# A change to a kernel

A Trainium2 kernel in raw Bass. Each change is traced through the code before it is run; then its result is given, and at the end why.

## The inputs

From the reference program:

~~~python
kernel_name = 'mk_gnn_preln_d2_gnn_r8_2c0e8a'
~~~

The reference program's inputs, by name, type and shape:

~~~text
x: float32 [3750, 256]
src: int32 [63750]
dst: int32 [63750]
edge_type_8: int32 [63750]
L0_gnn_conv_weights: float32 [8, 4, 256, 64]
L0_gnn_attn_l: float32 [8, 4, 64]
L0_gnn_attn_r: float32 [8, 4, 64]
L0_gnn_h_bias: float32 [256]
L1_gnn_W_in: float32 [256, 256]
L1_gnn_b_in: float32 [256]
L1_gnn_W_agg: float32 [3, 256, 256]
L1_gnn_W_self: float32 [3, 256, 256]
L1_gnn_b_hid: float32 [3, 256]
L1_gnn_W_out: float32 [256, 256]
L1_gnn_b_out: float32 [256]
~~~

## The kernel

This version passes the check below. Parts that the changes do not touch are left out, as marked.

~~~python
import concourse.bass as bass
from concourse import mybir
from collections import namedtuple
from contextlib import ExitStack, nullcontext
FP32 = mybir.dt.float32
BF16 = mybir.dt.bfloat16
F16 = mybir.dt.float16
I16 = mybir.dt.int16
U16 = mybir.dt.uint16
F32R = mybir.dt.float32r
I32 = mybir.dt.int32
ALU = mybir.AluOpType
ACT = mybir.ActivationFunctionType
AX = mybir.AxisListType
P = 128
N, E, F, R, H, D = 3750, 63750, 256, 8, 4, 64
LAYERS = 3
K2 = F // P
NBLK = (N + P - 1) // P
NC = 8
CW = 4 * P
NP = NC * CW
NTAB = (NBLK + 1) * P
RH = R * H
U, G = 12, 3
QT = 4
NQT = U // QT
UH = U * H
TB = U * G
ADDED = U
TURNS = -(-E // (P * TB))
TURNS_SORTED = -(-(E + ADDED * N) // (P * TB))
SUBS = TURNS * G
CT, CR = 7, 4
T = CT * P
NS = T // U
PADSRC = NBLK * P
FE = F + H
# ... lines 39 to 42 left out
WK, CQ = 16, 512
# ... lines 44 to 56 stand in the diff
ERB, CHB = 2, 3
# ... lines 58 to 61 left out
WLEN = 9604
Build = namedtuple("Build", "free pair evicted")
class Chain:
    def __init__(self, eng, sem, before=0):
        self.eng, self.sem, self.before, self.n = eng, sem, before, 0
    def link(self, ins):
        ins.then_inc(self.sem, 1)
        self.n += 1
        self.eng.wait_ge(self.sem, self.before + self.n)
def gnn_kernel(nc, x, src, dst, etype, conv_w, attn_l, attn_r, h_bias, w_in, b_in, w_agg, w_self,
               b_hid, w_out, b_out, out):
    ctx = ExitStack()
    with ctx:
# ... lines 75 to 77 left out
        def sb(name, shape, dt=FP32):
            return gat.enter_context(nc.sbuf_tensor(name, shape, dt))
# ... lines 80 to 83 left out
        def sem(name):
            names[name] = names.get(name, 0) + 1
            s = nc.alloc_semaphore(f"{name}_{names[name]}")
            phase_sems.append(s)
            return s
        passed = nc.alloc_semaphore("passed")
# ... lines 90 to 99 left out
        er_tab = dram("er_tab", [NTAB, RH])
# ... lines 101 to 105 left out
        dst_tab = dram("dst_tab", [CT, P, P], I16)
        pair_tab = dram("pair_tab", [CT, P, P, 2])
# ... lines 108 to 112 left out
        ones = kept("ones", [P, P])
        bh_c = kept("bh_c", [P, LAYERS, K2])
        flags_i = kept("flags_i", [1, 4], I32)
        PS = ctx.enter_context(nc.psum_tensor("PS", [P, 8, 512], FP32))
        work = sb("work", [P, WLEN])
        side = sb("side", [P, 4608])
        stg = sb("stg", [P, 9216])
        fidx_i = sb("fidx_i", [P, T + U], I32)
# ... lines 121 to 129 stand in the diff
        iota_c = sb("iota_c", [P, CQ], F16)
# ... lines 131 to 139 left out
        small = sb("small", [P, 64])
# ... lines 141 to 143 left out
        win_f = sb("win_f", [P, NTW])
        rel = sb("rel", [P, 8, DEPTH])
# ... lines 146 to 151 stand in the diff
        held = {}
        def turns_of(eng):
            return eng.value_load(turns_i[0:1, 0:1], min_val=TURNS, max_val=TURNS_SORTED)
# ... lines 155 to 161 stand in the diff
        def loaded(b):
            return 16 * sum(BLOCK_W[c] for c in range(b % 4, b + 1, 4))
        def load_pairs(sp, b):
            if b >= 4:
                sp.wait_ge(s_cl[b % 4], loaded(b - 4))
            edges = pair_tab.rearrange("c p j a -> (c p j) a")
            for k, at in enumerate(edge_starts(sp, FIRST_W[b], BLOCK_W[b])):
# ... lines 169 to 179 stand in the diff
            dve.wait_ge(s_cl[b % 4], loaded(b))
            dve.wait_ge(built.pair, first * DEPTH + 1)
            dve.tensor_tensor(rel[:, 0:many, :], pairs_in[:, first:first + many, :, 0],
# ... lines 183 to 206 stand in the diff
        def when(eng, flag):
# ... lines 208 to 218 left out
        def wait_past(eng, s, count):
            if not isinstance(count, int) or count > 0:
                eng.wait_ge(s, count)
# ... lines 222 to 230 left out
        key, dstm, srcr, typr = [hrow(i) for i in range(4)]
        raw = [hrow(4 + i).bitcast(I32) for i in range(4)]
        s_pad, s_rl, s_cv = sem("pads_set"), sem("rows_loaded"), sem("rows_converted")
        s_tail = sem("tails_set")
        whole, rest = divmod(E - 3 * P * P, P)
        attn = [side[:, 2048 * i:2048 * (i + 1)] for i in range(2)]
        with nc.Block() as block:
# ... lines 238 to 248 left out
            def _(pool):
# ... lines 250 to 252 left out
                pool.iota(lists_i[:, CQ:], pattern=[[P, NTW]], base=0, channel_multiplier=0).then_inc(s_io, 1)
# ... lines 254 to 259 stand in the diff
                pool.memset(dstloc[:, CR * P:T], -1.0).then_inc(s_tail, 1)
                at = 0
# ... lines 262 to 268 stand in the diff
                    dve.memset(buf[:, 3:CR, :], v).then_inc(s_pad, 1)
# ... lines 270 to 272 left out
# ... lines 273 to 278 stand in the diff
                c.link(dve.tensor_copy(win_f[:, :], lists_i[:, CQ:]))
# ... lines 280 to 283 left out
        base_r, last_r = stg[0:1, 0:T], stg[0:1, T:2 * T]
# ... lines 285 to 325 left out
        with nc.Block() as block:
            @block.vector
            def _(dve):
# ... lines 329 to 335 left out
                c.link(dve.tensor_tensor(stg[0:1, 2600:2600 + T - 1], last_r[0:1, 0:T - 1], base_r[0:1, 1:T],
# ... lines 337 to 342 stand in the diff
# ... lines 343 to 491 left out
        dst16 = stg[:, 8000:8000 + CR * P // 2].bitcast(I16).rearrange("p (c j) -> p c j", c=CR)
        def tile_tables(c0, c1, flag=None):
# ... lines 494 to 502 left out
            with nc.Block() as block:
                @block.vector
                def _(dve):
                    with when(dve, flag):
# ... lines 507 to 514 left out
                        c.link(dve.scalar_tensor_tensor(cut(colq), cut(colq), 1.0, cut(quarter), ALU.add, ALU.mult))
# ... lines 516 to 524 stand in the diff
                        e.link(dve.tensor_scalar(dsel[:, 1:NS], dsel[:, 1:NS], iota_p[:, :], None, ALU.is_equal))
                        for i, to in enumerate((typ_t, dstloc, fidx_i, code_t, col_t)):
# ... lines 527 to 532 left out
                            while at < c1 * P:
# ... lines 534 to 548 left out
                                at = end
# ... lines 550 to 557 stand in the diff
                            for c in range(c0, c1):
                                mm = pe.transpose(PS[:, i, (c - c0) * P:(c - c0 + 1) * P], fr[:, c, :], ident[:, :])
                            mm.then_inc(s_tt, 1)
                @block.gpsimd
                def _(pool):
                    with when(pool, flag):
# ... lines 564 to 568 left out
                        c.link(pool.tensor_tensor(m[:, :, 0, 1:P], k[:, :, 0:P - 1], k[:, :, 1:P], ALU.subtract))
# ... lines 570 to 580 stand in the diff
# ... lines 581 to 604 left out
        hi, lo, many, upto, none, over = [stg[0:1, 5200 + 256 * i:5200 + 256 * i + NTW] for i in range(6)]
# ... lines 606 to 743 left out
        s_bs, s_vr, s_sd, s_rs, s_hn, s_tp, s_ht, s_el, s_ee, s_et = [sem(x) for x in (
            "stats_done", "var_ready", "std_done", "rstd_done", "hn_ready", "hn_turned", "ht_ready",
            "el_ready", "el_kept", "el_stored")]
# ... lines 747 to 843 left out
# ... lines 844 to 851 stand in the diff
        fout = stg[:, 7936:7936 + 2 * 2 * FE].rearrange("p (s r f) -> p s r f", s=2, r=2)
# ... lines 853 to 857 left out
        BOUND = PS[:, 5:7, :]
        LAST = N - (NC - 1) * CW - P
# ... lines 860 to 866 stand in the diff
# ... lines 867 to 875 left out
        fac_x, fac = sb("fac_x", [1, 2 * H]), sb("fac", [1, 2 * H])
# ... lines 877 to 884 stand in the diff
        EXT = FE
# ... lines 886 to 899 stand in the diff
             "rows_summed", "rows_ready", "rows_stored")]
        def settle(eng, i):
            if not isinstance(i, int):
                eng.sem_inc(passed, 1)
        def num(i, j, per, plus):
            return i * (G * per) + (j * per + plus)
        def after(i, j, d):
# ... lines 907 to 912 stand in the diff
            return max(0, min(QT, TILES - s * U - q * QT))
        s_mk = [sem(f"masks_loaded{v}") for v in range(2)]
# ... lines 915 to 941 left out
        def walk(eng, step, part, begin, behind, finish):
# ... lines 943 to 948 left out
            with when(eng, 2):
# ... lines 950 to 956 left out
                part(NC)
# ... lines 958 to 963 stand in the diff
                def gather(s, sem_, idx):
                    pool.indirect_dma_start(
                        out=ring[:, s, 0:FE], out_offset=None, in_=feat_tab[:, :],
                        in_offset=bass.IndirectOffsetOnAxis(ap=idx, axis=0)).then_inc(sem_, 16)
                with when(pool, 3):
                    for s in range(SUBS):
                        i, j = at(s)
                        for q in range(NQT):
                            if s >= G:
                                pool.wait_ge(s_gat, num(i, j, NQT, q + 1 - (G - 1) * NQT))
                            for u in range(q * QT, q * QT + real_of(s, q)):
# ... lines 975 to 993 stand in the diff
                        q, slot = 4 * b + cc, cc % 2
# ... lines 995 to 1000 left out
                        act.activation(fout[:, slot, :, 0:F], PS[:, cc, :].rearrange("p (r f) -> p r f", r=2), ACT.Copy
                                       ).then_inc(s_fe, 1)
                        act.copy(fout[:, slot, :, F:FE],
                                 elr[:, b, 0, 2 * cc * H:(2 * cc + 2) * H].rearrange("p (r h) -> p r h", r=2)
                                 ).then_inc(s_fe, 1)
# ... lines 1006 to 1018 stand in the diff
                    act.activation(WEIGHT_PS, by_head(BACK_PS)[:, :, 0:QT].rearrange("p h t -> p t h"), ACT.Exp)
                    act.activation(tiles, by_head(BACK_PS).rearrange("p h t -> p t h"), ACT.Exp).then_inc(s_ex, 1)
                    act.activation(fac[:, 0:H], fac_x[:, 0:H], ACT.Exp).then_inc(s_fx, 1)
# ... lines 1022 to 1029 left out
                def index(i, j, q):
# ... lines 1031 to 1049 stand in the diff
                    if not last:
                        act.wait_ge(s_rs, num(i, j, 2, 2))
                        weigh(*nxt)
                    keep(i, j)
                    if not last:
                        act.wait_ge(s_ex, num(*nxt, 1, 2))
                        for half in range(2):
                            scale(*nxt, 1, half)
# ... lines 1058 to 1094 left out
                def finish():
# ... lines 1096 to 1100 left out
                    input_kept(NC - 1)
# ... lines 1102 to 1111 stand in the diff
                        scale(0, 0, 1, half)
                walk(act, step, part, begin, behind, finish)
                with when(act, 1):
                    with act.Fori(0, REAL) as w:
                        upto = pairs_of(act, w)[1]
                        act.wait_ge(again.free, upto + RING)
                        act.wait_ge(s_counts_stored, w * 16 + 16)
# ... lines 1119 to 1125 stand in the diff
                        q = 4 * b + cc
# ... lines 1127 to 1133 left out
                                           start=(k == 0), stop=(k == K2 - 1))
# ... lines 1135 to 1145 stand in the diff
                    pe.wait_ge(s_c1, num(i, j, 1, 1))
                    pe.wait_ge(s_ex, num(i, j, 1, 1))
# ... lines 1148 to 1173 left out
                def quarter_sum(i, j, q):
                    pe.wait_ge(s_oh, num(i, j, NQT, q + 1))
                    if q:
                        pe.wait_ge(s_sa, num(i, j, NQT - 1, q))
# ... lines 1178 to 1205 stand in the diff
                    if inside(*far):
                        er_of(*far)
                def turn_rows(d):
# ... lines 1209 to 1242 left out
                def finish():
# ... lines 1244 to 1249 stand in the diff
                    turn_ends(0, 0)
                    turn_carries(0, 0).then_inc(s_cd, 1)
                    turn_back(0, 0)
# ... lines 1253 to 1259 stand in the diff
                        first, upto = pairs_of(pe, w)
# ... lines 1261 to 1268 left out
                        pe.wait_ge(again.evicted, w + 2)
                        pe.wait_ge(s_rest_taken, w + 2)
                        pe.sem_inc(passed, 1)
# ... lines 1272 to 1283 stand in the diff
                for s in (s_er, s_sel, s_ex, s_grp):
                    dve.sem_inc(s, 1)
                dve.sem_inc(s_ev, G)
                dve.sem_inc(s_in, 1)
                w = 0
                for b in range(NBLK):
                    many = BLOCK_W[b]
                    shift_codes(dve, b)
# ... lines 1292 to 1301 stand in the diff
                        tmask[:, :, :], typ_t[:, tiles_of(i, j, 0, U)].unsqueeze(2).to_broadcast([P, U, R]),
                        iota_w[:, 0:R].unsqueeze(1).to_broadcast([P, U, R]), ALU.is_equal))
                    dve.wait_ge(s_er, num(i, j, 1, 2))
# ... lines 1305 to 1375 left out
                def scale(i, j):
                    dve.wait_ge(s_ex, num(i, j, 1, 2))
                    tiles = slice(j * U, j * U + QT)
                    rows = ring[:, tiles, 0:F].rearrange("p u (h d) -> p u h d", h=H)
# ... lines 1380 to 1386 stand in the diff
                        score(*nxt)
                    onehots(i, j, NQT - 1)
                    if not last:
# ... lines 1390 to 1406 stand in the diff
# ... lines 1407 to 1422 left out
# ... lines 1423 to 1430 stand in the diff
# ... lines 1431 to 1437 left out
                def finish():
# ... lines 1439 to 1444 stand in the diff
                    with dve.Fori(0, REAL) as w:
# ... lines 1446 to 1454 left out
                        dve.wait_ge(again.evicted, w + 2)
                        dve.wait_ge(s_rest_stored, w * 16 + 16)
                        dve.tensor_tensor(counts[:, 1, :], PS[:, BBS[0], :], counts[:, 0, :], ALU.subtract
# ... lines 1458 to 1464 stand in the diff
# ... lines 1465 to 1471 left out
# ... lines 1472 to 1477 stand in the diff
# ... lines 1478 to 1492 left out
                def base_of(i, j):
                    sp.load([base_held], base_i[0:1, bass.ds(num(i, j, 1, 0), 1)])
                    return sp.snap(base_held, min_val=0, max_val=N - 1)
# ... lines 1496 to 1507 stand in the diff
                    rows = mask_tab.rearrange("c p n -> (c p) n")
# ... lines 1509 to 1542 left out
                sp.wait_ge(s_fm, 4 * NBLK)
                for to, w in ((win, w_in), (wout, w_out)):
                    sp.dma_start(to, w.rearrange("(k p) n -> p k n", p=P)).then_inc(s_w, 16)
# ... lines 1546 to 1555 stand in the diff
                    load_dst(*at(3))
                    for s in range(SUBS):
# ... lines 1558 to 1564 left out
# ... lines 1565 to 1570 stand in the diff
# ... lines 1571 to 1577 left out
# ... lines 1578 to 1588 stand in the diff
# ... lines 1589 to 1591 left out
# ... lines 1592 to 1598 stand in the diff
                    sp.wait_ge(s_stored[k], 16 * ((NREAL + KEPT_W - 1 - k) // KEPT_W))
                with when(sp, 1):
                    sp.sem_inc(s_counts_stored, 16)
# ... lines 1602 to 1613 left out
        PARTS = NBLK // KB
# ... lines 1615 to 1629 left out
        SUMS = lambda ug, n: PS[:, 2 * (ug % 3):2 * (ug % 3) + 2, 0:n]
# ... lines 1631 to 1962 left out
~~~

## The check

Each version is built for the chip and then run in the instruction-level simulator with its race detector on. The run must end, and the outputs must be finite and agree with the reference within bounds. A version can fail by a data race, a semaphore race, a deadlock, NaN or inf, wrong values, a read of memory that it has not written, or a refusal by the build. The simulator fills memory that was never written with NaN and refuses most reads of bytes that still belong to an earlier tile.

## Change 1, to the kernel above

~~~diff
--- before.py
+++ after.py
@@ -44,13 +44,22 @@
 NQ = P // WK
 NREAL = -(-N // WK)
 NTW = NBLK * P // WK
-BLOCK_W = [NREAL * (b + 1) // NBLK - NREAL * b // NBLK for b in range(NBLK)]
+STEP_W = [2 if 1 <= s < SUBS - 1 else 0 for s in range(SUBS)]
+EARLY_W = NREAL - sum(STEP_W)
+BLOCK_W = [EARLY_W * (b + 1) // NBLK - EARLY_W * b // NBLK for b in range(NBLK)]
+STEP_FIRST = [EARLY_W + sum(STEP_W[0:s]) for s in range(SUBS + 1)]
+LOT_W = 5
+LATE_LOTS = [(w, min(LOT_W, NREAL - w)) for w in range(EARLY_W, NREAL, LOT_W)]
+NEAR = 32
+NGRP = U // 4
+ER_KEPT = SUBS * NGRP
 ROWS = NTW * WK
 TILES, TILES_SORTED = -(-E // P), -(-(E + ADDED * N) // (4 * P)) * 4
 DEPTH = 3
 RING = 8
 GRAIN = 32
 BBS = (4, 5, 6, 7)
+LATE_BBS = (4, 7)
 KEPT_W = 4
 EARLY = 10
 OUTS = (0, 1, 7)
@@ -121,9 +130,11 @@
         dstloc = sb("dstloc", [P, T], F16)
         typ_t = sb("typ_t", [P, T], F16)
         code_t, col_t = sb("code_t", [P, T]), sb("col_t", [P, T])
-        nodebase, nodeid, dsel = sb("nodebase", [P, NS]), sb("nodeid", [P, NS]), sb("dsel", [P, NS])
+        nodebase, dsel = sb("nodebase", [P, NS]), sb("dsel", [P, NS])
+        near_i = sb("near_i", [P, NGRP * (NS + 1)], I32)
+        iota_n = sb("iota_n", [P, 1])
         base_i = sb("base_i", [1, NS], I32)
-        idx_ring = sb("idx_ring", [P, TB], I32)
+        idx_ring = sb("idx_ring", [P, TB + G * NGRP], I32)
         io_i = sb("io_i", [P, P + 1], I32)
         iota_w = sb("iota_w", [P, P])
         iota_p = sb("iota_p", [P, 1])
@@ -146,6 +157,7 @@
         edge_i = sb("edge_i", [1, NTW], I32)
         lo_i = sb("lo_i", [1, NTW], I32)
         past_i = sb("past_i", [1, NTW + 1], I32)
+        pairs_in = sb("pairs_in", [P, NREAL, DEPTH, 2])
         code = side[:, 0:512].bitcast(F16).rearrange("p (s n) -> p s n", s=RING)
         other = side[:, 512:2560].bitcast(F16).rearrange("p (s n) -> p s n", s=RING)
         counts = side[:, 2560:3584].bitcast(F16).rearrange("p (s n) -> p s n", s=KEPT_W)
@@ -155,7 +167,7 @@
         starts_held = []
         def edge_starts(sp, first, many):
             if not starts_held:
-                starts_held.extend(sp.alloc_register(f"edges{k}") for k in range(max(BLOCK_W)))
+                starts_held.extend(sp.alloc_register(f"edges{k}") for k in range(max(LOT_W, *BLOCK_W)))
             regs = starts_held[0:many]
             sp.load(regs, edge_i[0:1, bass.ds(first, many)])
             return [sp.snap(r, min_val=0, max_val=T * P - DEPTH * P) for r in regs]
@@ -169,11 +181,17 @@
                 sp.dma_start(pairs_in[:, FIRST_W[b] + k, :, :].rearrange("p t a -> p (t a)"),
                              edges[bass.ds(at, DEPTH * P), :].rearrange("(p t) a -> p (t a)", t=DEPTH)
                              ).then_inc(s_cl[b % 4], 16)
+        def load_late_pairs(sp, lot):
+            edges = pair_tab.rearrange("c p j a -> (c p j) a")
+            first, many = LATE_LOTS[lot]
+            for k, at in enumerate(edge_starts(sp, first, many)):
+                sp.dma_start(pairs_in[:, first + k, :, :].rearrange("p t a -> p (t a)"),
+                             edges[bass.ds(at, DEPTH * P), :].rearrange("(p t) a -> p (t a)", t=DEPTH)
+                             ).then_inc(s_lp, 16)
         built = Build(*[nc.alloc_semaphore(a) for a in ("pair_free", "pair_ready", "window_evicted")])
-        s_rel = nc.alloc_semaphore("codes_shifted")
+        s_rel, s_lp = nc.alloc_semaphore("codes_shifted"), nc.alloc_semaphore("late_pairs_loaded")
         s_cl = [nc.alloc_semaphore(f"pairs_loaded{i}") for i in range(4)]
         FIRST_W = [sum(BLOCK_W[0:b]) for b in range(NBLK + 1)]
-        pairs_in = work[:, 8192:8192 + NREAL * DEPTH * 2].rearrange("p (w t a) -> p w t a", w=NREAL, t=DEPTH)
         s_stored = [nc.alloc_semaphore(f"window_stored{i}") for i in range(KEPT_W)]
         def shift_codes(dve, b):
             first, many = FIRST_W[b], BLOCK_W[b]
@@ -183,24 +201,34 @@
                               win_f[:, first:first + many].unsqueeze(2).to_broadcast([P, many, DEPTH]), ALU.subtract
                               ).then_inc(s_rel, 1)
             dve.wait_ge(s_rel, b + 1)
+        def shift_late_codes(dve):
+            many = NREAL - EARLY_W
+            dve.wait_ge(s_lp, 16 * many)
+            dve.tensor_tensor(pairs_in[:, EARLY_W:NREAL, :, 0], pairs_in[:, EARLY_W:NREAL, :, 0],
+                              win_f[:, EARLY_W:NREAL].unsqueeze(2).to_broadcast([P, many, DEPTH]), ALU.subtract
+                              ).then_inc(s_rel, 1)
+            dve.wait_ge(s_rel, NBLK + 1)
+        def bank_of(w):
+            return BBS[w % len(BBS)] if w < EARLY_W else LATE_BBS[w % len(LATE_BBS)]
         def window_dve(dve, w, k):
             dve.wait_ge(built.free, w * DEPTH + DEPTH)
             for j in range(DEPTH):
                 s = (w * DEPTH + j) % RING
-                dve.tensor_scalar(code[:, s, :], iota_c[:, 0:P], rel[:, k, j:j + 1], None, ALU.is_equal)
+                key_of = rel[:, k, j:j + 1] if w < EARLY_W else pairs_in[:, w, j, 0:1]
+                dve.tensor_scalar(code[:, s, :], iota_c[:, 0:P], key_of, None, ALU.is_equal)
                 dve.tensor_scalar(other[:, s, :], iota_c[:, :], pairs_in[:, w, j, 1:2], None, ALU.is_equal
                                   ).then_inc(built.pair, 1)
         def window_pe(pe, w):
-            wait_past(pe, built.evicted, w + 1 - len(BBS))
+            wait_past(pe, built.evicted, w + 1 - len(BBS if w < EARLY_W else LATE_BBS))
             for j in range(DEPTH):
                 s = (w * DEPTH + j) % RING
                 pe.wait_ge(built.pair, w * DEPTH + (j + 2))
-                pe.matmul(PS[:, BBS[w % len(BBS)], :], code[:, s, :], other[:, s, :], start=(j == 0), stop=(j == DEPTH - 1)
+                pe.matmul(PS[:, bank_of(w), :], code[:, s, :], other[:, s, :], start=(j == 0), stop=(j == DEPTH - 1)
                           ).then_inc(built.free, 1)
         def window_act(act, w):
             act.wait_ge(built.free, w * DEPTH + (DEPTH + RING))
             wait_past(act, s_stored[w % KEPT_W], w // KEPT_W * 16)
-            act.activation(counts[:, w % KEPT_W, :], PS[:, BBS[w % len(BBS)], :], ACT.Copy).then_inc(built.evicted, 1)
+            act.activation(counts[:, w % KEPT_W, :], PS[:, bank_of(w), :], ACT.Copy).then_inc(built.evicted, 1)
         def window_sp(sp, w):
             sp.wait_ge(built.evicted, w + 1)
             sp.dma_start(a_tab[w * P:(w + 1) * P, :], counts[:, w % KEPT_W, :]).then_inc(s_stored[w % KEPT_W], 16)
@@ -254,6 +282,7 @@
                 for a, v in zip((key, dstm, srcr, typr), (N - 1, -1, PADSRC, 0)):
                     pool.memset(a[:, CR:CT, :], float(v)).then_inc(s_tail, 1)
                 pool.memset(fidx_i[:, CR * P:T + U], 0).then_inc(s_tail, 1)
+                pool.memset(near_i[:, NGRP * NS:], 0).then_inc(s_tail, 1)
                 pool.memset(col_t[:, CR * P:T], -1.0).then_inc(s_tail, 1)
                 pool.memset(code_t[:, CR * P:T], 0.0).then_inc(s_tail, 1)
                 pool.memset(typ_t[:, CR * P:T], 0.0).then_inc(s_tail, 1)
@@ -262,7 +291,7 @@
                 for c, end in enumerate(CHUNK_END):
                     pool.memset(thr[0:1, at:end + 1], float(c * CW)).then_inc(s_tail, 1)
                     at = end + 1
-                pool.wait_ge(s_tail, 9 + NC)
+                pool.wait_ge(s_tail, 10 + NC)
             @block.vector
             def _(dve):
                 for v, buf in zip((N - 1, -1, PADSRC, 0), raw):
@@ -273,6 +302,9 @@
                 dve.wait_ge(s_io, 2)
                 c.link(dve.tensor_copy(iota_w[:, :], io_i[:, 0:P]))
                 c.link(dve.tensor_copy(iota_p[:, :], io_i[:, P:P + 1]))
+                for j in range(4):
+                    c.link(dve.tensor_scalar(iota_n[NEAR * j:NEAR * (j + 1), :], iota_p[NEAR * j:NEAR * (j + 1), :],
+                                             -float(NEAR * j), None, ALU.add))
                 c.link(dve.tensor_scalar(ident[:, :], iota_w[:, :], iota_p[:, :], None, ALU.is_equal))
                 dve.wait_ge(s_io, 4)
                 c.link(dve.tensor_copy(iota_c[:, :], lists_i[:, 0:CQ]))
@@ -337,6 +369,11 @@
                                          ALU.is_gt))
                 c.link(dve.tensor_reduce(small[0:1, 24:25], stg[0:1, 2600:2600 + T - 1], AX.X, ALU.add))
                 c.link(dve.tensor_tensor(small[0:1, 24:25], small[0:1, 23:24], small[0:1, 24:25], ALU.add))
+                wide = stg[0:1, 2600:2600 + T]
+                c.link(dve.tensor_tensor(wide, last_r[0:1, 0:T], base_r[0:1, 0:T], ALU.subtract))
+                c.link(dve.tensor_scalar(wide, wide, float(NEAR - 1), None, ALU.is_gt))
+                c.link(dve.tensor_reduce(small[0:1, 22:23], wide, AX.X, ALU.add))
+                c.link(dve.tensor_tensor(small[0:1, 24:25], small[0:1, 22:23], small[0:1, 24:25], ALU.add))
                 late = stg[0:1, 3800:3800 + SUBS]
                 c.link(dve.tensor_tensor(late, base_r[0:1, 0:SUBS * U:U], thr[0:1, :], ALU.is_lt))
                 c.link(dve.tensor_reduce(small[0:1, 31:32], late, AX.X, ALU.add))
@@ -516,9 +553,14 @@
                         c.link(dve.tensor_scalar(cut(colq), cut(colq), 1.0, None, ALU.subtract))
                         e = Chain(dve, s_te)
                         dve.wait_ge(s_bb, 1)
-                        pb = PS[:, 6, 0:NS]
-                        e.link(dve.tensor_copy(nodebase[:, :], pb))
-                        e.link(dve.tensor_scalar(nodeid[:, :], nodebase[:, :], iota_p[:, :], None, ALU.add))
+                        pb = PS[:, 5:7, :].rearrange("p a n -> p (a n)")
+                        e.link(dve.tensor_copy(nodebase[:, :], pb[:, 0:NS * U:U]))
+                        for j in range(4):
+                            own = slice(NEAR * j, NEAR * (j + 1))
+                            e.link(dve.tensor_scalar(
+                                near_i[own, 0:NGRP * NS].rearrange("p (s g) -> p s g", g=NGRP),
+                                pb[own, 0:NS * U].rearrange("p (s j g) -> p s j g", s=NS, j=4)[:, :, j, :],
+                                iota_n[own, :], None, ALU.add))
                         e.link(dve.tensor_copy(base_i[:, :], base_r[0:1, 0:NS * U:U]))
                         e.link(dve.memset(dsel[:, 0:1], 0.0))
                         e.link(dve.tensor_tensor(dsel[:, 1:NS], nodebase[:, 1:NS], nodebase[:, 0:NS - 1], ALU.subtract))
@@ -550,8 +592,9 @@
                 @block.tensor
                 def _(pe):
                     with when(pe, flag):
-                        pe.matmul(PS[:, 6, 0:NS], ones[0:1, :], base_r[0:1, 0:NS * U:U],
-                                  start=True, stop=True).then_inc(s_bb, 1)
+                        pe.matmul(PS[:, 5, :], ones[0:1, :], base_r[0:1, 0:512], start=True, stop=True)
+                        pe.matmul(PS[:, 6, 0:T - 512], ones[0:1, :], base_r[0:1, 512:T], start=True, stop=True
+                                  ).then_inc(s_bb, 1)
                         for i, fr in enumerate(turned):
                             if i >= 2:
                                 pe.wait_ge(s_f, (1, 5, 9)[i - 2])
@@ -570,11 +613,13 @@
                         c.link(pool.tensor_tensor(m[:, :, 1, :], k[:, :, 0:1].to_broadcast([P, nc_, P]), k, ALU.subtract))
                         c.link(pool.tensor_tensor(m[:, :, 2, :], k, k[:, :, P - 1:P].to_broadcast([P, nc_, P]),
                                                   ALU.subtract))
-                        c.link(pool.tensor_copy(dst16[:, 0:nc_, :], cut(dstm)))
+                        c.link(pool.tensor_tensor(k, cut(dstm), cut(key)[:, :, 0:1].to_broadcast([P, nc_, P]),
+                                                  ALU.subtract))
+                        c.link(pool.tensor_copy(dst16[:, 0:nc_, :], k))
                 @block.sync
                 def _(sp):
                     with when(sp, flag):
-                        sp.wait_ge(s_mk, 6)
+                        sp.wait_ge(s_mk, 7)
                         sp.dma_start(mask_tab[c0:c1, :, :].rearrange("c p n -> p c n"),
                                      mk_all[:, 0:nc_, :, :].rearrange("p c m j -> p c (m j)")).then_inc(s_ms, 16)
                         sp.dma_start(dst_tab[c0:c1, :, :].rearrange("c p j -> p c j"), dst16[:, 0:nc_, :]
@@ -844,8 +889,9 @@
         wse = wbuf[:, 2560:4096].rearrange("p (l k n) -> p l k n", l=LAYERS, k=K2)
         ring = work[:, 0:TB * RW].rearrange("p (s f) -> p s f", s=TB)
         onehot = stg[:, 0:U * P].rearrange("p (s n) -> p s n", s=U)
-        onehotT = stg[:, U * P:2 * U * P]
-        dst_b = stg[:, 3072:3072 + U * P // 2].bitcast(I16)
+        onehotT = stg[:, U * P:U * P + NGRP * P]
+        er_win = stg[:, 2048:2048 + NGRP * P].rearrange("p (g n) -> p g n", g=NGRP)
+        dst_b = stg[:, 3072:3072 + NGRP * P // 2].bitcast(I16)
         x_first, mid, h0, hn_b = [stg[:, 3840 + 1024 * i:4864 + 1024 * i] for i in range(4)]
         xb = [x_first, side[:, 3584:4608]]
         hin = stg[:, 7936:7936 + 4 * RW].rearrange("p (b f) -> p b f", b=4)
@@ -860,7 +906,7 @@
         hn = b4(hn_b)
         outs = sb("outs", [P, G, RW])
         dcol = sb("dcol", [P, G])
-        er_win = sb("er_win", [P, RH])
+        er_near = sb("er_near", [P, ER_KEPT, RH])
         er_sel = sb("er_sel", [P, G, UH])
         tmask = sb("tmask", [P, U, R])
         tsel = sb("tsel", [P, U, R, H])
@@ -877,8 +923,8 @@
         carried = sb("carried", [1, RW])
         pad_row = sb("pad_row", [1, FE])
         rden = sb("rden", [P, 4, H])
-        IOTA_PS = PS[:, 4, 0:P]
-        WEIGHT_PS = PS[:, 4, 2 * P:2 * P + QT * H].rearrange("p (t h) -> p t h", h=H)
+        IOTA_PS = PS[:, ERB, U * RH:U * RH + P]
+        WEIGHT_PS = PS[:, CHB, 488:488 + QT * H].rearrange("p (t h) -> p t h", h=H)
         V_PS, A_PS, F_PS = PS[0:UH, CHB, 0:P], PS[0:1, CHB, 128:128 + UH], PS[0:1, CHB, 176:176 + UH]
         CD_PS, BACK_PS, ROW_PS = PS[0:UH, CHB, 224:226], PS[:, CHB, 0:UH], PS[0:1, CHB, 226:226 + FE]
         by_head = lambda a: a.rearrange("p (h t) -> p h t", h=H)
@@ -886,14 +932,16 @@
         (s_fm, s_fe, s_hz, s_in, s_pr) = [nc.alloc_semaphore(a) for a in (
             "feat_summed", "feat_kept", "h_zeroed", "step_buffers_set", "pad_row_stored")]
         s_fs = [nc.alloc_semaphore(f"feat_stored{i}") for i in range(2)]
+        s_en = nc.alloc_semaphore("near_er_gathered")
+        s_eg = [nc.alloc_semaphore(f"step_er_gathered{j}") for j in range(G)]
         (s_ix, s_gat, s_sa, s_sd, s_oh, s_db, s_ew, s_oT, s_er, s_sel, s_c1, s_v, s_c2, s_r, s_c3, s_cd, s_c4,
-         s_bk, s_ex, s_fx, s_rs, s_grp, s_ev, s_hs, s_kc, s_kp, s_dc, s_ip, s_pd, s_ab) = [sem(a) for a in (
+         s_bk, s_ex, s_fx, s_rs, s_grp, s_ev, s_hs, s_kc, s_kp, s_dc, s_ip, s_pd) = [sem(a) for a in (
              "idx_ready", "quarter_summed", "quarters_scaled", "first_quarter_scaled", "onehots_ready", "dst_loaded",
              "er_window_loaded", "onehotT_ready", "er_ready", "er_selected", "scores_ready",
              "scores_turned", "rows_scanned", "ends_rowed", "carries_ready", "carries_turned", "shifted_ready",
              "shifted_turned", "weights_ready", "carry_factor_ready", "carried_ready", "group_summed", "group_kept",
              "group_stored", "chain_links", "select_links", "row_chosen",
-             "psum_constants_set", "pads_set", "distances_ready")]
+             "psum_constants_set", "pads_set")]
         (s_w, s_hl, s_sx, s_x1, s_xb, s_bs, s_vr, s_sd2, s_rs2, s_hn, s_t2, s_ht, s_wi, s_h0, s_t3, s_tb, s_st) = [sem(a) for a in (
              "weights_loaded", "h_loaded", "x1_stored", "x1_steps", "x1_biased", "stats_done", "var_ready",
              "std_done", "rstd_done", "hn_ready", "hn_turned", "ht_ready", "input_layer_summed", "h0_kept",
@@ -907,6 +955,10 @@
             return i + (j + d) // G, (j + d) % G
         def ahead(i, j):
             return after(i, j, 3 if isinstance(i, int) else 2)
+        def out_bank(i, j):
+            return OUTS[(i * G + j) % 2] if isinstance(i, int) else OUTS[j]
+        def near_slot(i, j):
+            return (i * G + j) * NGRP if isinstance(i, int) else j * NGRP
         def inside(i, j):
             return not isinstance(i, int) or i * G + j < SUBS
         def real_of(s, q):
@@ -958,6 +1010,12 @@
         with nc.Block() as block:
             @block.gpsimd
             def _(pool):
+                def gather_er(slot, sem_, idx):
+                    pool.indirect_dma_start(
+                        out=er_near[:, slot, :], out_offset=None, in_=er_tab[:, :],
+                        in_offset=bass.IndirectOffsetOnAxis(ap=idx, axis=0)).then_inc(sem_, 16)
+                for k in range(ER_KEPT):
+                    gather_er(k, s_en, near_i[:, k:k + 1])
                 for slot in range(2):
                     pool.wait_ge(s_fs[slot], 16 * 2 * NBLK)
                 pool.wait_ge(s_pr, 16)
@@ -975,19 +1033,28 @@
                                 gather(j * U + u, s_ga[j * NQT + q], fidx_i[:, s * U + u:s * U + u + 1])
                 with when(pool, 2):
                     n = turns_of(pool)
+                    pool.wait_ge(s_en, 16 * ER_KEPT)
+                    def er_gathers(i, j):
+                        for g in range(NGRP):
+                            gather_er(j * NGRP + g, s_eg[j], idx_ring[:, TB + j * NGRP + g:TB + j * NGRP + g + 1])
                     def gathers(i, j):
                         for q in range(NQT):
                             pool.wait_ge(s_ix, num(i, j, NQT, q + 1))
                             settle(pool, i)
+                            if q == 0:
+                                er_gathers(i, j)
                             for u in range(j * U + q * QT, j * U + (q + 1) * QT):
                                 gather(u, s_ga[j * NQT + q], idx_ring[:, u:u + 1])
                     with pool.Fori(0, n) as i:
                         for j in range(G):
                             gathers(i, j)
                     gathers(n, 0)
+                    pool.wait_ge(s_ix, num(n, 1, NQT, 1))
+                    pool.sem_inc(passed, 1)
+                    er_gathers(n, 1)
             @block.scalar
             def _(act):
-                act.wait_ge(s_in, 7)
+                act.wait_ge(s_in, 8)
                 w = 0
                 for b in range(NBLK):
                     for cc in range(4):
@@ -1006,13 +1073,6 @@
                         act.wait_ge(s_fe, 2 * q + 2)
                         act.dma_start(feat_tab[0:PADSRC * R, :].rearrange("(n r) f -> n r f", r=R)[
                             b * P:(b + 1) * P, 2 * cc:2 * cc + 2, :], fout[:, slot, :, :]).then_inc(s_fs[slot], 16)
-                def make_turned(i, j):
-                    act.wait_ge(s_db, num(i, j, 16, 16))
-                    act.wait_ge(s_er, num(i, j, 1, 1))
-                    act.activation(onehotT, dst_b, ACT.Abs, scale=-1.0, bias=nodeid[:, bass.ds(num(i, j, 1, 0), 1)]
-                                   ).then_inc(s_ab, 1)
-                    act.wait_ge(s_ab, num(i, j, 1, 1))
-                    act.activation(onehotT, onehotT, ACT.Relu, scale=-1.0, bias=1.0).then_inc(s_oT, 1)
                 def weigh(i, j):
                     tiles = ring[:, j * U:(j + 1) * U, F:FE]
                     act.wait_ge(s_bk, num(i, j, 1, 1))
@@ -1031,19 +1091,22 @@
                     act.wait_ge(s_gat, num(i, j, NQT, q + 1 + NQT))
                     act.sem_inc(passed, 1)
                     t = (j * NQT + q) * QT
+                    if q == 0:
+                        act.copy(idx_ring[:, TB + j * NGRP:TB + (j + 1) * NGRP],
+                                 near_i[:, bass.ds(num(i, j, NGRP, G * NGRP), NGRP)])
                     act.copy(idx_ring[:, t:t + QT], fidx_i[:, bass.ds(num(i, j, U, G * U + q * QT), QT)]).then_inc(s_ix, 1)
                 def keep(i, j):
                     act.wait_ge(s_grp, num(i, j, 1, 2))
                     act.wait_ge(s_hs, num(i, j, 16, 16))
-                    act.activation(outs[:, j, 0:EXT], PS[:, OUTS[j], 0:EXT], ACT.Copy).then_inc(s_ev, 1)
+                    act.activation(outs[:, j, 0:EXT], PS[:, out_bank(i, j), 0:EXT], ACT.Copy).then_inc(s_ev, 1)
                 def step(i, j, last=False):
-                    nxt, far = after(i, j, 1), ahead(i, j)
+                    nxt = after(i, j, 1)
                     for half in range(2):
                         scale(i, j, 2, half)
-                    if inside(*far):
-                        make_turned(*far)
                     if isinstance(i, int):
                         between(i * G + j)
+                        for w in range(*STEP_FIRST[i * G + j:i * G + j + 2]):
+                            window_act(act, w)
                     else:
                         for q in range(NQT):
                             index(i, j, q)
@@ -1102,10 +1165,11 @@
                     rows_kept(NC - 1)
                 def begin(dynamic):
                     if dynamic:
+                        act.copy(idx_ring[:, TB:TB + G * NGRP], near_i[:, 0:G * NGRP])
                         for q in range(G * NQT):
                             act.copy(idx_ring[:, q * QT:(q + 1) * QT], fidx_i[:, q * QT:(q + 1) * QT]).then_inc(s_ix, 1)
-                    for v in range(2 if dynamic else 3):
-                        make_turned(0, v)
+                        for w in range(EARLY_W, NREAL):
+                            window_act(act, w)
                     weigh(0, 0)
                     act.wait_ge(s_ex, 2)
                     for half in range(2):
@@ -1119,7 +1183,7 @@
                         act.activation(counts[:, 0, :], PS[:, BBS[0], :], ACT.Copy).then_inc(again.evicted, 1)
             @block.tensor
             def _(pe):
-                pe.wait_ge(s_in, 7)
+                pe.wait_ge(s_in, 8)
                 w = 0
                 for b in range(NBLK):
                     for cc in range(4):
@@ -1135,11 +1199,12 @@
                         mm.then_inc(s_fm, 1)
                 def er_of(i, j):
                     pe.wait_ge(s_oT, num(i, j, 1, 1))
-                    pe.wait_ge(s_ew, num(i, j, 16, 16))
+                    pe.wait_ge(s_ew, num(i, j, 64, 64))
                     pe.wait_ge(s_sel, num(i, j, 1, 1))
                     settle(pe, i)
-                    for u in range(U):
-                        mm = pe.matmul(PS[:, ERB, u * RH:(u + 1) * RH], onehotT[:, u * P:(u + 1) * P], er_win[:, :],
+                    found = PS[:, ERB, 0:U * RH].rearrange("p (j g n) -> p g j n", j=4, g=NGRP)
+                    for g in range(NGRP):
+                        mm = pe.matmul(found[:, g, :, :], onehotT[:, g * P:(g + 1) * P], er_win[:, g, :],
                                        start=True, stop=True)
                     mm.then_inc(s_er, 1)
                 def turn_scores(i, j):
@@ -1178,28 +1243,33 @@
                     else:
                         pe.wait_ge(s_sd, num(i, j, 1, 1))
                     if q == 0:
-                        pe.wait_ge(s_ev, num(i, j, 1, 1))
+                        pe.wait_ge(s_ev, num(i, j, 1, 2 if isinstance(i, int) else 1))
                         settle(pe, i)
                     for u in range(QT):
                         t = q * QT + u
-                        mm = pe.matmul(PS[:, OUTS[j], 0:EXT], onehot[:, t, :], ring[:, j * U + t, 0:EXT],
+                        mm = pe.matmul(PS[:, out_bank(i, j), 0:EXT], onehot[:, t, :], ring[:, j * U + t, 0:EXT],
                                        start=(t == 0), stop=(t == U - 1), skip_group_check=True)
                     mm.then_inc(s_gat, 1)
                 def step(i, j, last=False):
                     nxt, far = after(i, j, 1), ahead(i, j)
                     if not last:
                         turn_scores(*nxt)
+                    late = range(*STEP_FIRST[i * G + j:i * G + j + 2]) if isinstance(i, int) else ()
                     quarter_sum(i, j, 0)
+                    for w in late[0:1]:
+                        window_pe(pe, w)
                     if not last:
                         turn_ends(*nxt)
                     quarter_sum(i, j, 1)
+                    for w in late[1:]:
+                        window_pe(pe, w)
                     if not last:
                         turn_carries(*nxt)
                     old_row(i, j)
                     quarter_sum(i, j, 2)
                     pe.wait_ge(s_rs, num(i, j, 2, 2))
                     settle(pe, i)
-                    pe.matmul(PS[0:1, OUTS[j], 0:EXT], ones[0:1, 0:1], carried[:, 0:EXT], start=False, stop=True,
+                    pe.matmul(PS[0:1, out_bank(i, j), 0:EXT], ones[0:1, 0:1], carried[:, 0:EXT], start=False, stop=True,
                               skip_group_check=True).then_inc(s_grp, 1)
                     if not last:
                         turn_back(*nxt)
@@ -1244,6 +1314,10 @@
                     part(NC - 1)
                     part(NC)
                 def begin(dynamic):
+                    if dynamic:
+                        for w in range(EARLY_W, NREAL):
+                            window_pe(pe, w)
+                        pe.wait_ge(built.evicted, NREAL)
                     er_of(0, 0)
                     er_of(0, 1)
                     turn_scores(0, 0)
@@ -1253,7 +1327,7 @@
                     if not dynamic:
                         er_of(0, 2)
                 pe.wait_ge(s_fe, 2 * 4 * NBLK)
-                pe.wait_ge(built.evicted, NREAL)
+                pe.wait_ge(built.evicted, EARLY_W)
                 walk(pe, step, part, begin, behind, finish)
                 with when(pe, 1):
                     with pe.Fori(0, REAL) as w:
@@ -1272,12 +1346,13 @@
             @block.vector
             def _(dve):
                 dve.memset(outs[:, :, :], 0.0).then_inc(s_in, 1)
+                dve.memset(er_win[:, :, :], 0.0).then_inc(s_in, 1)
                 dve.memset(pad_row[:, 0:F], 0.0).then_inc(s_in, 1)
                 dve.memset(pad_row[:, F:FE], -BIG).then_inc(s_in, 1)
                 dve.memset(a_row[:, :], -BIG).then_inc(s_in, 1)
                 dve.memset(d_row[:, :], -BIG).then_inc(s_in, 1)
                 dve.memset(fac[:, :], 1.0).then_inc(s_in, 1)
-                dve.wait_ge(s_in, 6)
+                dve.wait_ge(s_in, 7)
                 dve.sem_inc(built.free, RING)
                 dve.sem_inc(built.pair, 1)
                 dve.sem_inc(s_gat, NQT)
@@ -1292,10 +1367,22 @@
                     for k in range(many):
                         window_dve(dve, w + k, k)
                     w += many
-                dve.wait_ge(built.evicted, NREAL)
+                if EARLY_W < NREAL:
+                    shift_late_codes(dve)
+                dve.wait_ge(s_fe, 2 * 4 * NBLK)
                 dve.tensor_copy(IOTA_PS, iota_w[:, :]).then_inc(s_ip, 1)
                 dve.wait_ge(s_ip, 1)
                 tiles_of = lambda i, j, q, n: bass.ds(num(i, j, U, q * QT), n)
+                def make_turned(i, j):
+                    dve.wait_ge(s_db, num(i, j, 16, 16))
+                    dve.wait_ge(s_er, num(i, j, 1, 1))
+                    settle(dve, i)
+                    dve.tensor_scalar(onehotT, dst_b, iota_n[:, :], None, ALU.is_equal).then_inc(s_oT, 1)
+                def late_windows(s, part):
+                    if s < SUBS:
+                        first, end = STEP_FIRST[s:s + 2]
+                        for w in range(first, end)[part]:
+                            window_dve(dve, w, 0)
                 def select(i, j):
                     c = Chain(dve, s_kp, num(i, j, 2, 0))
                     c.link(dve.tensor_tensor(
@@ -1380,7 +1467,7 @@
                     dve.tensor_tensor(rows, rows, WEIGHT_PS.unsqueeze(3).to_broadcast([P, QT, H, D]), ALU.mult
                                       ).then_inc(s_sd, 1)
                 def step(i, j, last=False):
-                    nxt, then = after(i, j, 1), after(i, j, 2)
+                    nxt, then, far = after(i, j, 1), after(i, j, 2), ahead(i, j)
                     if not isinstance(i, int):
                         dve.tensor_copy(dcol[:, j:j + 1], dsel[:, bass.ds(num(i, j, 1, 0), 1)]).then_inc(s_dc, 1)
                     if not last:
@@ -1390,17 +1477,24 @@
                         scan(*nxt)
                     if isinstance(i, int) and inside(*then):
                         select(*then)
+                    if inside(*far) and isinstance(i, int):
+                        make_turned(*far)
                     if not last:
                         carry(*nxt)
                         onehots(*nxt, 0)
                         shift(*nxt, now=(i, j))
+                        if isinstance(i, int):
+                            late_windows(i * G + j + 1, slice(0, 1))
                     else:
                         dve.wait_ge(s_cd, num(*nxt, 1, 1))
                         bring(i, j)
                     if not last:
                         scale(*nxt)
                         onehots(*nxt, 1)
-                    if not isinstance(i, int):
+                    if isinstance(i, int):
+                        late_windows(i * G + j + 1, slice(1, None))
+                    else:
+                        make_turned(*far)
                         select(*then)
                 def part(c):
                     if c == NC:
@@ -1423,8 +1517,15 @@
                     dve.tensor_tensor(b4(xc), b4(xc), bout_b[:, :].unsqueeze(1).to_broadcast([P, 4, F]), ALU.add
                                       ).then_inc(s_xb, 1)
                 def begin(dynamic):
+                    if dynamic:
+                        for w in range(EARLY_W, NREAL):
+                            window_dve(dve, w, 0)
+                    for v in range(2):
+                        make_turned(0, v)
                     for v in range(2):
                         select(0, v)
+                    if not dynamic:
+                        make_turned(0, 2)
                     score(0, 0)
                     scan(0, 0)
                     carry(0, 0, first=True)
@@ -1439,6 +1540,7 @@
                     part(NC - 1)
                 walk(dve, step, part, begin, behind, finish)
                 with when(dve, 1):
+                    dve.wait_ge(built.evicted, NREAL)
                     dve.sem_inc(s_rest_taken, 1)
                     dve.sem_inc(again.free, RING)
                     dve.sem_inc(again.evicted, 1)
@@ -1458,7 +1560,7 @@
                                           ).then_inc(s_rest_taken, 1)
             @block.sync
             def _(sp):
-                sp.wait_ge(s_in, 7)
+                sp.wait_ge(s_in, 8)
                 sp.dma_start(feat_tab[PADSRC * R:PADSRC * R + 1, :], pad_row[:, :]).then_inc(s_pr, 16)
                 def load_x(c):
                     xc = b4(xb[c % 2])
@@ -1472,6 +1574,10 @@
                 for b in range(NBLK):
                     if b + EARLY < NBLK:
                         load_pairs(sp, b + EARLY)
+                    else:
+                        for lot in range((b - NBLK + EARLY) * len(LATE_LOTS) // EARLY,
+                                         (b - NBLK + EARLY + 1) * len(LATE_LOTS) // EARLY):
+                            load_late_pairs(sp, lot)
                     for _ in range(BLOCK_W[b]):
                         window_sp(sp, w)
                         w += 1
@@ -1496,12 +1602,21 @@
                 def load_dst(i, j):
                     wait_past(sp, s_oT, num(i, j, 1, 0))
                     settle(sp, i)
-                    sp.dma_start(dst_b, dst_tab.rearrange("(o c) p j -> o (c p j)", o=1)[
-                        :, bass.ds(num(i, j, U * P, 0), U * P)].to_broadcast([P, U * P])).then_inc(s_db, 16)
-                def load_er(i, j):
+                    rows = dst_tab.rearrange("(o c) p j -> o (c p j)", o=1)[:, bass.ds(num(i, j, U * P, 0), U * P)]
+                    sp.dma_start(dst_b,
+                                 rows.rearrange("o (j e) -> (o j) e", j=4).unsqueeze(1).to_broadcast([4, NEAR, NGRP * P])
+                                 ).then_inc(s_db, 16)
+                def load_er(i, j, from_steps=False):
                     sp.wait_ge(s_er, num(i, j, 1, 1))
                     settle(sp, i)
-                    sp.dma_start(er_win[:, :], er_tab[bass.ds(base_of(i, j), P), :]).then_inc(s_ew, 16)
+                    if not isinstance(i, int) or from_steps:
+                        sp.wait_ge(s_eg[j], i * (16 * NGRP) + 16 * NGRP)
+                        settle(sp, i)
+                    slot = j * NGRP if from_steps else near_slot(i, j)
+                    for k in range(4):
+                        own = slice(NEAR * k, NEAR * (k + 1))
+                        sp.dma_start(er_win[own, :, RH * k:RH * (k + 1)], er_near[own, slot:slot + NGRP, :]
+                                     ).then_inc(s_ew, 16)
                 def load_masks(i, j, v, behind):
                     wait_past(sp, s_c4, num(i, j, 1, 1 - behind))
                     settle(sp, i)
@@ -1546,10 +1661,11 @@
                 for to, w in ((wag, w_agg), (wse, w_self)):
                     sp.dma_start(to.rearrange("p l k n -> p (l k) n"),
                                  w.rearrange("l (k p) n -> p (l k) n", p=P)).then_inc(s_w, 16)
-                for j in range(2):
-                    load_dst(0, j)
-                    load_er(0, j)
+                sp.wait_ge(s_en, 16 * ER_KEPT)
                 with when(sp, 3):
+                    for j in range(2):
+                        load_dst(0, j)
+                        load_er(0, j)
                     load_dst(*at(2))
                     load_er(*at(2))
                     load_masks(0, 1, 1, 2)
@@ -1565,6 +1681,8 @@
                         if s + 2 < SUBS:
                             load_masks(*at(s + 2), s % 2, 2)
                         store_group(i, j)
+                        for w in range(*STEP_FIRST[s:s + 2]):
+                            window_sp(sp, w)
                         if ended(s, 3) is not None:
                             store_x1(ended(s, 3))
                         if ended(s, 4) is not None:
@@ -1578,11 +1696,16 @@
                     finished()
                 with when(sp, 2):
                     n = turns_of(sp)
+                    for w in range(EARLY_W, NREAL):
+                        window_sp(sp, w)
+                    for j in range(2):
+                        load_dst(0, j)
+                        load_er(0, j, True)
                     load_masks(0, 1, 0, 1)
                     def turn(i):
                         for j in range(G):
                             load_dst(*after(i, j, 2))
-                            load_er(*after(i, j, 2))
+                            load_er(*after(i, j, 2), True)
                             load_masks(*after(i, j, 2), 0, 1)
                             store_group(i, j)
                     for c in range(NC):
@@ -1592,7 +1715,7 @@
                         reload(c)
                     store_part(NC)
                     finished()
-                    for s, per in ((s_mk[0], 16 * (H + 1)), (s_db, 16), (s_ew, 16)):
+                    for s, per in ((s_mk[0], 16 * (H + 1)), (s_db, 16), (s_ew, 64)):
                         sp.wait_ge(s, n * (G * per) + 2 * per)
                         sp.sem_inc(passed, 1)
                 for k in range(KEPT_W):
~~~

### Trace

1. Diff in order.
   - Constants: STEP_W, EARLY_W, LOT_W, NGRP, LATE_BBS.
   - Buffers: `nodeid` goes; `near_i`, `iota_n`, a longer `idx_ring`, and `pairs_in` out of `work`.
   - Late pair loads on `s_lp`; late codes, with banks 4 and 7 for late windows.
   - Setup: tail count 9 to 10, `iota_n`, the `wide` test.
   - Tables: `near_i` from PSUM banks 5 and 6; `dst16` becomes an offset; `s_mk` 6 to 7.
   - Step buffers: shorter `onehotT`, `er_win` in `stg`, `er_near`; IOTA_PS to bank 2, WEIGHT_PS to bank 3.
   - Pool gathers er rows (`s_en`, `s_eg`); `make_turned` moves ACT to DVE; `er_of` has 3 matmuls.
   - Static outputs use banks 0 and 1; late windows run inside steps; `s_in` 7 to 8; `s_ew` 16 to 64.

2. Constants. TURNS is 14, SUBS 42, NREAL 235. STEP_W sums to 40*2 = 80, so EARLY_W is 155; STEP_FIRST[1] = 155 and STEP_FIRST[41] = 235. LATE_LOTS has 16 lots over b = 20..29. `s_lp` reaches 16*80 = 1280, which `shift_late_codes` waits for in full. `s_rel` goes to 31 = NBLK + 1. Agreed.

3. Can late windows block? Window 155 on DVE in step 0 waits `built.free` 468; 8 preset plus 465 early matmuls give 473. Window 156 needs 471, met. Window 157 in step 1 needs 474, so one matmul of 155. PE issues 155 in step 1 after `quarter_sum(i, j, 0)`, before `turn_carries(*nxt)`, and DVE reaches 157 after `shift`. ACT's `window_act(155)` waits 476, which is 468 matmuls, all of 155. PE 157 waits evicted 156, given by ACT in step 1. Last: step 40 runs 233 and 234; DVE built them in step 39. No cycle in the printed lines.

4. Banks of late windows. 155 goes to bank 7, 156 to bank 4; `built.evicted` at least EARLY_W precedes the walk. Static `out_bank` uses 0 and 1 only. `quarter_sum` for step s waits `s_ev` s+2; 3 are preset, so s-1 evictions, covering step s-2, the earlier user of that bank. Dynamic mode uses bank 7 for outputs, after `pe.wait_ge(built.evicted, NREAL)`. Closed.

5. `counts` slots: `window_act` waits `s_stored[w % 4]` for the store four windows back, issued by SP two steps earlier after `store_group`. That waits on nothing of the later step. `code` and `other` stay in side 0:2560, `counts` in 2560:3584; `xb[1]` starts at 3584.

6. WEIGHT_PS in bank 3: columns 488:504, after ROW_PS ending at 226+260 = 486. Does PE write bank 3 while DVE `scale` reads it? The next bank-3 matmul is `turn_scores`, which waits `s_c1` from `score`; DVE issues that after `scale`, and the Trainium skill calls its queue strict FIFO. Ordered.

7. IOTA_PS in bank 2: columns 384:512 beside `er_of` columns 0:384. The copy waits `s_fe` 240, so bank 2's feature reads are over. Bytes are disjoint, and the skill says a start flag clears bits, not data. Bank collision is the question: PE `er_of(*far)` follows `turn_back(*nxt)`, thus `shift`, thus `onehots(*nxt, 0)`. But `onehots(*nxt, 1)` follows `scale(*nxt)`, which waits `s_ex`, and no printed wait orders that after `er_of`. The skill says a TensorE write against a VectorE read in one bank and quadrant collides at any column. The body of `onehots` is left out, so its read of IOTA_PS is not established. In time, `er_of` starts directly after `turn_back`, while DVE first needs ACT's exponentials and a 1024-element multiply. The place remains open, not proved.

8. `near_i`. NS = 74, NGRP = 3: 222 columns plus 3 zeroed, 225. The static gather uses 126. The dynamic last read at i = 23, j = 2 is 23*9+6+9 = 222..224, within the zeroed tail. PSUM: 512 columns in bank 5, 384 in bank 6; 888 are read. DVE parts start at 0, 32, 64, 96 in output, PSUM input and `iota_n` alike. Largest index is 3749+31 = 3780, below 30*128 = 3840. Legal.

9. Values of er. `dst_b` partition group j receives tiles 3j..3j+2 of the step, compared with p-32j. `er_win` has block k on partitions 32k..32k+31 and zeros elsewhere. Output `found[:, g, j, :]` lands at tile 3j+g, the old order. A tile spanning above 31 nodes raises the count in small[24]. Pad destinations give a negative offset and match nothing.

10. First writers. `er_win` is memset, counted in `s_in`: seven memsets, wait 7, then `dve.sem_inc(s_in, 1)` makes 8; SP waits 8 before its DMAs. `er_near` is complete at `s_en` 16*126 before `load_er`. `onehotT` ends at 1920, `er_win` spans 2048:2432, `dst_b` starts at 3072. Whether feature operands occupy those `stg` columns at the memset lies in lines left out.

11. `load_er` makes four DMAs on one semaphore; `er_of` waits all 64, and the next load waits `s_er`. The full count means every transfer landed, as the skill requires.

12. `make_turned` on DVE. In begin: 0 runs; 1 waits `er_of(0,0)`; `er_of(0,1)` needs `select(0,0)`, which follows on DVE; then 2 waits `er_of(0,1)`. In step s, s+3 waits `er_of(s+2)`, at PE's end of step s-1. Removing the ACT instructions leaves `s_oT` with one increment each. No cycle.

13. Dynamic er slots. The gather for s+3 waits `s_ix`, issued after `quarter_sum(s, 0)`, which follows `er_of(s)` and thus the read of that `er_near` slot. The index copy precedes the incrementing ACT copy in FIFO order. The tail `er_gathers(n, 1)` has its index. Closed.

14. `dst16`: one link more, and `s_mk` 7 agrees. The `dst_b` DMA pairs [128,384] with [4,32,384], equal in elements. Growth in SBUF is about 22 KiB; the total cannot be formed from the printed lines.

15. Forecast: counts and orders close throughout. The riskiest new access is IOTA_PS beside `er_of` in bank 2; disjoint columns close the byte question, while the bank question is only eased by timing. A pass is expected, with a bank conflict as the main alternative.

Verdict before the run: it passes the check (chance of passing: 64 in 100).

### Result

The version failed with a data race.

~~~text
PsumBankConflict: PSUM bank conflict (core 0): DVE READ(PS) and the earlier PE WRITE(PS) both use PSUM bank 2, partitions 0-31, and nothing orders them: the earlier instruction is PE instruction #927 and engine DVE is only synchronized with PE instructions through #924.
Prior Instruction I-12164 :  PE Matmult out=[dt.float32@PS_set+1088:[[4096, 128], [96, 4], [1, 32]]] in=[dt.float32@stg_set+2304:[[9216, 128], [1, 128]], dt.float32@stg_set+1792:[[9216, 128], [1, 128]]] start_tensor_calc=True stop_tensor_calc=True tile_size=(128, 128) tile_position=(0, 0)  update:S[er_ready_1]++1
Current Instruction I-18740 : DVE TensorTensor wait:S[quarter_summed_1]>=2 out=[dt.float32@stg_set+512:[[9216, 128], [1, 512]]] in=[dt.float32@PS_set+1408:[[4096, 128], [0, 4], [1, 128]], dt.float16@dstloc_set+4:[[896, 128], [1, 4], [0, 128]]] op=AluOpType.is_equal  update:S[onehots_ready_1]++1
~~~

## Trying a fix

Step 7 left exactly this place open: DVE's read at PS+1408 is IOTA_PS, PE #927 at PS+1088 is `er_of`'s third matmul, and DVE knows PE only through #924. No bank is free throughout the walk, so the constant should be read from `iota_w` in SBUF.

~~~diff
--- before.py
+++ after.py
@@ -924,5 +924,5 @@
         pad_row = sb("pad_row", [1, FE])
         rden = sb("rden", [P, 4, H])
-        IOTA_PS = PS[:, ERB, U * RH:U * RH + P]
+        IOTA_PS = iota_w[:, 0:P]
         WEIGHT_PS = PS[:, CHB, 488:488 + QT * H].rearrange("p (t h) -> p t h", h=H)
         V_PS, A_PS, F_PS = PS[0:UH, CHB, 0:P], PS[0:1, CHB, 128:128 + UH], PS[0:1, CHB, 176:176 + UH]
@@ -1371,6 +1371,4 @@
                     shift_late_codes(dve)
                 dve.wait_ge(s_fe, 2 * 4 * NBLK)
-                dve.tensor_copy(IOTA_PS, iota_w[:, :]).then_inc(s_ip, 1)
-                dve.wait_ge(s_ip, 1)
                 tiles_of = lambda i, j, q, n: bass.ds(num(i, j, U, q * QT), n)
                 def make_turned(i, j):
~~~

`onehots` now takes the same fp32 numbers from SBUF, both inputs starting at partition 0, so it no longer touches bank 2 and needs no order against `er_of`. The wait on `s_fe` stays, since it also holds back writes into `stg`. No space is added. The risks are a left-out wait on `s_ip`, which is unlikely, and a second fault in the late windows or the dynamic walk that this conflict hid. Chance of passing: 77 in 100.

The patched version passed the check.

The run confirms that the reported conflict is gone and that no other showed; the patched version was not run on a chip. The patch cures the fault by taking the read out of PSUM and adds no wait. It gives up the PSUM copy, so `onehots` has two SBUF inputs. That "No bank is free" assumes left-out uses of banks 5 and 6, of which only `BOUND` is printed here. Whether the kept wait on `s_fe` is needed also rests on left-out lines, which say what the feature phase keeps in `stg`.

## Why change 1 failed

The deciding rule is the Trainium skill's PSUM page: two engines on one bank and quadrant need an order, whatever their columns. Before the change `IOTA_PS` sat in bank 4, away from `er_of`, and `dve.wait_ge(built.evicted, NREAL)` came before its copy.

A run on a chip can be harmed: overlapping accesses raise `PSUM_COLLISION` and mostly give readers wrong data. Whether these two overlap there was not run.

The trace in hindsight. Step 7 had the fault in hand. It noted that "no printed wait orders that after `er_of`" and cited the collision rule, then left the place "open, not proved" beside an estimate that `er_of` would run early. An estimate of time is no order. Step 15 then wrote that "counts and orders close throughout", which is false for this pair, and forecast a pass with a bank conflict as the main alternative.

Step 7 also tried only the steady step, while the message names the prologue: `dstloc_set+4` and `stg_set+512` are the second quarter of step 0. In the printed `begin`, PE runs `turn_back(0, 0)`, then `er_of(0, 2)`, whose three matmuls fit #925 to #927, while DVE goes on through the weights. There `dve.sem_inc(s_gat, NQT)` already meets a wait on `s_gat` at 2, so that wait needs no PE work.

Step 6 did for `WEIGHT_PS` what step 7 lacked: it followed `s_c1` from the DVE read to the next PE write.

To carry over. When a change brings accesses of two different engines into one PSUM bank and 32-partition quadrant, reads included, look for a semaphore path, direct or through other engines, between each such pair, the prologue included; disjoint columns and likely timing supply none.
